# A change to a kernel

A Trainium2 kernel in raw Bass. Each change is traced through the code before it is run; then its result is given, and at the end why.

## The inputs

From the reference program:

~~~python
kernel_name = 'mk_recurrent_d2_jaxref_r8_f7e1cc'
~~~

The reference program's inputs, by name, type and shape:

~~~text
L0_attn_x: float32 [4, 256, 256]
L0_attn_Wq: float32 [256, 256]
L0_attn_Wk: float32 [256, 256]
L0_attn_Wv: float32 [256, 256]
L0_attn_Wo: float32 [256, 256]
L0_ffn_router_weight: float32 [16, 256]
L0_ffn_router_bias: float32 [16]
L0_ffn_gate_up_proj: float32 [16, 256, 512]
L0_ffn_gate_up_proj_bias: float32 [16, 512]
L0_ffn_down_proj: float32 [16, 256, 256]
L0_ffn_down_proj_bias: float32 [16, 256]
L1_attn_Wqk: float32 [256, 256]
L1_attn_bqk: float32 [256]
L1_attn_Wv: float32 [256, 256]
L1_attn_bv: float32 [256]
L1_attn_Wu: float32 [256, 256]
L1_attn_bu: float32 [256]
L1_attn_Wo: float32 [256, 256]
L1_attn_bo: float32 [256]
L1_attn_ln_g: float32 [256]
L1_attn_ln_b: float32 [256]
L1_ffn_router_w: float32 [256, 32]
L1_ffn_w_gate: float32 [32, 256, 96]
L1_ffn_w_up: float32 [32, 256, 96]
L1_ffn_w_down: float32 [32, 96, 256]
L1_ffn_ws_gate: float32 [256, 512]
L1_ffn_ws_up: float32 [256, 512]
L1_ffn_ws_down: float32 [512, 256]
~~~

## The kernel

This version passes the check below. Parts that the changes do not touch are left out, as marked.

~~~python
import concourse.bass as bass
from concourse import mybir
from contextlib import ExitStack
P = 128
D = 256
KD = D // P
TOK = 1024
NTT = TOK // P
TOPK = 4
HEADS, DH = 16, 16
BATCH, SEQ = 4, 256
HALF = 8
# ... lines 13 to 16 left out
LIMIT, ALPHA = 7.0, 1.702
EPS = 1e-5
PARTS = 2.0 ** 15
HALF_ROWS = P // 2
# ... lines 21 to 23 left out
NT0, NT1 = tiles_needed(E0, P), tiles_needed(E1, HALF_ROWS)
C_ID, C_IOTA, C_TOK, C_MASK, C_TRI, C_BD, C_PMOD, C_PART, C_HALF, C_END = (0, 128, 256, 264, 520, 648, 776, 777, 778, 779)
# ... lines 26 to 39 left out
    for w, scale in ((0, -np.float32(DH) ** -0.5), (1, np.float32(1.0))):
# ... lines 41 to 46 left out
def build_program(nc, x, consts, wqkv0, wo0, wr0, rb0, gub0, dnb0, gu0, dn0,
# ... lines 48 to 51 left out
    with ctx:
        def sb(name, shape, dt=f32):
            return ctx.enter_context(nc.sbuf_tensor(name, shape, dt))
# ... lines 55 to 57 left out
        ys_dram = [nc.dram_tensor(f"sorted_rows{n}", (nt * P, D), f32, kind="Internal").ap()
                   for n, nt in ((0, NT0), (1, NT1))]
        cst = sb("cst", [P, C_END])
        ident = cst[:, C_ID:C_ID + P]
# ... lines 62 to 67 left out
        maskz = cst[:, C_MASK:C_MASK + 2 * P]
# ... lines 69 to 72 left out
        ones_e = sb("ones_e", [P, E1])
        big = sb("experts", [P, E0 * KD * 2 * F0 + E0 * KD * D])
# ... lines 75 to 96 left out
        att = sb("att", [P, 8192])
        til = sb("til", [P, 5120])
# ... lines 99 to 102 left out
        heads_qk = [big[:, at:at + 4096].rearrange("p (w q t) -> p w q t", w=2, q=4) for at in (4096, 8192)]
# ... lines 104 to 111 left out
        xg = til[:, 0:1024].rearrange("p (s n) -> p s n", s=4)
        xgT = til[:, 1024:1536].rearrange("p (s k t) -> p s k t", s=2, k=KD)
        gbuf = til[:, 1536:2048].rearrange("p (s n) -> p s n", s=2)
        ubuf = til[:, 2048:2560].rearrange("p (s n) -> p s n", s=2)
        sig = til[:, 2560:3072].rearrange("p (s n) -> p s n", s=2)
        hT = til[:, 3584:4096].rearrange("p (s k t) -> p s k t", s=2, k=KD)
        ybuf = til[:, 4096:5120].rearrange("p (s n) -> p s n", s=4)
        xgT1 = til[:, 1024:2048].rearrange("p (s c k t) -> p s c k t", s=2, c=2, k=KD)
        rows_h = til[:, 2048:2560].rearrange("p (s c n) -> p s c n", s=2, c=2)
        sig1 = til[:, 2560:3072].rearrange("p (s c n) -> p s c n", s=2, c=2)
        hT1 = til[0:F1, 3584:4096].rearrange("p (s c t) -> p s c t", s=2, c=2)
        xn_free = xn[:, :, :].rearrange("p t n -> p (t n)")
        gu_second = [xn_free[:, n * 384:(n + 1) * 384] for n in range(4)]
# ... lines 125 to 131 stand in the diff
        shs = til[:, 2048:3072].rearrange("p (s t) -> p s t", s=2)
        a1T = til[:, 3072:3584].rearrange("p (s k t) -> p s k t", s=2, k=KD)
        fbuf = til[:, 3584:4096].rearrange("p (s n) -> p s n", s=2)
        fsig = til[:, 512:1536].rearrange("p (s n) -> p s n", s=4)
        rou = sb("rou", [P, 3584])
        ohs = [a.bitcast(bf16) for a in (big[:, 15360:15616], rou[:, 0:512])]
        sl4 = rou[:, 512:1536]
        amat = rou[:, 1536:3584].bitcast(fp16).rearrange("p (i h n j) -> p i h n j", i=NTT, h=2, j=2)
# ... lines 140 to 182 left out
        wtile = sb("wtile", [P, NT1])
        stk = sb("stk", [P, 2, 2, SEQ])
        ost = stk[:, 0, :, 0:P]
        wbs = [a.bitcast(fp16)
# ... lines 187 to 192 stand in the diff
        ps = ctx.enter_context(nc.psum_tensor("ps", [P, 8, 512], f32))
        psf = ps[:, :, :].rearrange("p b n -> p (b n)")
# ... lines 195 to 207 left out
        class Layer:
            def __init__(self, n):
# ... lines 210 to 224 left out
                self.wexp_out = sem(f"top_exps{n}")
# ... lines 226 to 230 left out
                self.lists = sem(f"lists_owners_weights{n}")
                self.xg_full = [sem(f"gathered{n}_{j}") for j in range(4)]
                self.xgT_done = sem(f"gathered_turned{n}")
                self.xgT_ready = sem(f"xgT_ready{n}")
# ... lines 235 to 257 left out
        L = [Layer(0), Layer(1)]
# ... lines 259 to 286 left out
        def run_tiles(s, stages):
            def slot4(work):
                return lambda t, j: work(t, t % 4)
            run_steps(s.NT, 4, [(lag, every, slot4(work)) for lag, every, work in stages])
# ... lines 291 to 295 left out
        def run_pairs(stages):
            run_steps(BATCH * HEADS // 2, BATCH * HEADS // 2, stages)
# ... lines 298 to 303 left out
        MIXED = (("up", 0), ("up", 1), ("keys", 0), ("up", 2), ("keys", 1), ("queries", 0), ("up", 3), ("keys", 2),
                 ("queries", 1), ("up", 4), ("keys", 3), ("queries", 2), ("up", 5), ("queries", 3))
        def place_head(eng, half, n):
            q, r, f = n // 8, n // 2 % 4, n % 2
            head = HALF * (4 * q + r)
# ... lines 309 to 314 stand in the diff
        def _(sp):
            x_rows = x.rearrange("(t p) d -> p t d", p=P)
# ... lines 317 to 341 left out
            def tile_weight(t):
                if t == 0:
                    sp.wait_ge(L[0].lists, 2)
# ... lines 345 to 350 left out
            def store_tiles(s):
                rows = ys_dram[s.n].rearrange("(t p) d -> t p d", p=P)
                def store(t, j):
                    sp.wait_ge(s.y_ready, t + 1)
                    sp.dma_start(rows[t], ybuf[:, j, :]).then_inc(s.y_stored[j], 16)
                def place_heads(half, k):
                    if k == 0:
                        sp.wait_ge(s_rope, NTT // 2 * (half + 1))
# ... lines 359 to 408 left out
        def _(po):
# ... lines 410 to 446 left out
            def rotate(i):
                at = slice(i % 2 * P, (i % 2 + 1) * P)
# ... lines 449 to 498 left out
        def _(ac):
# ... lines 500 to 502 left out
            def turned(s, i):
                ac.wait_ge(s.xT_done, i + 1)
                ac.activation(s.xnT[:, :, i * P:(i + 1) * P],
                              ps[:, i % 2, 0:D].rearrange("p (k t) -> p k t", k=KD), ACT.Copy).then_inc(s.xnT_ready, 1)
            def narrow(s, i):
                ac.wait_ge(s.nar_done, i + 1)
                to = v_rows[:, i, :] if s.n == 0 else u1r[:, i, :]
                ac.activation(to, ps[:, narrow_bank(s, i), 0:D], ACT.Copy).then_inc(s.nar_read, 1)
            def wide(s, i):
                ac.wait_ge(s.wide_done, i + 1)
                if s.n == 0:
                    ac.activation(qkT[:, i // 4, i % 4 // 2, i % 2, :], ps[:, 4 + i % 4, :], ACT.Copy).then_inc(s.wide_read, 1)
# ... lines 515 to 517 left out
            def top_exp(s):
                ac.wait_ge(s.lg_read, NTT // 2 + 1)
                ac.activation(wraw[:, :, :], wraw[:, :, :], ACT.Exp).then_inc(s.wexp_out, 1)
            def turn_and_project(s):
# ... lines 522 to 541 left out
                for upto in columns:
                    for i in upto:
                        ac.wait_ge(s.eq_ready, i + 1)
                        ac.activation(bmat[:, i, :, 0:s.NT, :], eqt[:, i, :, 0:s.NT, :], ACT.Copy, scale=tokid[:, i:i + 1]).then_inc(s.b_ready, 1)
                    if copied == s.n + 1 and s.n == 1:
                        top_exp(s)
                    wide(s, copied)
# ... lines 549 to 555 stand in the diff
                if i % 4 == 0:
                    ac.wait_ge(s_vst, (2, 8)[i // 4])
                ac.activation(vst[:, i, :, 0:DH], v_rows[:, i, :].rearrange("p (h d) -> p h d", d=DH), ACT.Copy).then_inc(s_vst, 1)
            def tiles(s):
                def turn(t, j):
# ... lines 561 to 567 stand in the diff
                    if p >= 2:
                        ac.wait_ge(s.gu_done, 2 * p - 2)
                    ac.activation(xgT1[:, p % 2, :, :, :], ps[:, p % 2, :].rearrange("p (c k t) -> p c k t", c=2, k=KD), ACT.Copy)\
# ... lines 571 to 577 stand in the diff
                    if p >= 2:
                        ac.wait_ge(s.h_ready, p - 1)
                    ac.activation(sig1[:, p % 2, :, 0:F1], ps[:, 2 + p % 2, 0:4 * F1].rearrange("p (c n) -> p c n", c=2)[:, :, 0:F1], ACT.Silu)\
                      .then_inc(s.sig_ready, 1)
                def copy_down(p):
                    t = 2 * p + 1
                    if p == 0:
                        ac.wait_ge(s_w1, 256)
                        ac.wait_ge(s.lists, 2)
                        ac.wait_ge(s_wo, BATCH)
# ... lines 588 to 594 left out
                    ac.activation(dn_second[t % 4], dn1_sb[:, bass.ds(e * D, D)], ACT.Copy).then_inc(s.dn_copied_act, 1)
                def weigh_two(p):
                    for t in (2 * p, 2 * p + 1):
                        weigh(t, t % 4)
                def weigh(t, j):
                    ac.wait_ge(s.y_done, t + 1 if s.n == 0 else t // 2 * 2 + 2)
                    if t >= 4:
# ... lines 602 to 614 stand in the diff
                        if k == 0:
                            ac.wait_ge(s_rope, NTT // 2 * (half + 1))
                        if 3 * k + 2 < 32:
                            place_head(ac, half, 3 * k + 2)
                def bias_rows(t, j):
                    if t == 14:
                        ac.wait_ge(s.rank_done, 4 + NTT)
                        ac.activation(wt_turned, ps[:, 4, :].bitcast(bf16), ACT.Copy).then_inc(s.wexp_out, 1)
                    if t in (17, 19, 21, 23):
                        b = (t - 17) // 2
                        ac.wait_ge(s.rank_done, 5 + NTT + b)
                        ac.activation(fsum2[:, 2 * b:2 * b + 2, :], ps[:, 5 - b % 2, :].rearrange("p (t n) -> p t n", t=2), ACT.Copy)\
                          .then_inc(s.wexp_out, 1)
                def row_silu(i, j):
                    ac.wait_ge(s_z, i * 3 + 3)
                    vu = rows1[:, 1:3, i, :]
                    ac.activation(vu, vu, ACT.Silu).then_inc(s_e, 1)
                if s.n == 1:
                    ac.wait_ge(s.xn_stored, 16 * NTT)
# ... lines 634 to 641 stand in the diff
                        if g == 0:
                            last_wide(0, 0)
# ... lines 644 to 654 left out
                        weigh_two(2 * g + 1)
                    def silu_rows(g):
# ... lines 657 to 672 stand in the diff
                if p >= 4:
                    ac.wait_ge(s_pv, p // 2 - 1)
                ac.activation(prT[2 * p % 8 + 1], ps[:, 5, 0:3 * P], ACT.Copy).then_inc(s_pTa, 1)
            def attended(n, j):
# ... lines 677 to 679 left out
                ac.activation(otb[:, n % 2 * SEQ:(n % 2 + 1) * SEQ], ps[:, 6, n % 2 * SEQ:(n % 2 + 1) * SEQ], ACT.Copy).then_inc(s_otr, 1)
            def turned0(n, j):
                ac.wait_ge(s_oT, n + 1)
                ac.activation(oTs[:, n % 2, :], ps[:, 7, 0:SEQ], ACT.Copy).then_inc(s_oTr, 1)
            def gate_tanh(b, j):
                ac.wait_ge(s_sum, b + 1)
# ... lines 686 to 693 stand in the diff
            tiles(L[1])
            ac.wait_ge(s_z, 3 * NTT)
            for b in range(BATCH):
                ac.activation(qexp[:, 2 * b:2 * b + 2, :], q1r[:, 2 * b:2 * b + 2, :], ACT.Exp).then_inc(s_qe, 1)
            def shared(n):
# ... lines 699 to 701 left out
                ac.activation(shs[:, n % 2, :], ps[:, n % 2, :], ACT.Silu).then_inc(s_shsig, 1)
# ... lines 703 to 722 left out
            for i in range(NTT):
# ... lines 724 to 731 left out
                ac.activation(fsig[:, i % 4, :], f1r[:, i, :], ACT.Silu).then_inc(L[1].fsig_ready, 1)
        @block.tensor
        def _(pe):
            now = [pe.alloc_register(f"expert_now{j}") for j in range(4)]
            before = [pe.alloc_register(f"expert_before{j}") for j in range(4)]
            def turn(s, i):
# ... lines 738 to 874 left out
            def tiles(s):
# ... lines 876 to 880 left out
                def experts(g, j):
# ... lines 882 to 889 left out
                def turn_two(p):
                    if p >= 2:
                        pe.wait_ge(s.xgT_ready, p - 1)
# ... lines 893 to 898 left out
                def up_two(p):
                    if p >= 2:
                        pe.wait_ge(s.h_ready, p - 1)
                    pe.wait_ge(s.xgT_ready, p + 1)
                    w = 2 * F1
                    for c in range(2):
                        t = 2 * p + c
                        at = slice(c * w, (c + 1) * w)
# ... lines 907 to 914 left out
                def turn_h_two(p):
                    if p == 0:
                        pe.wait_ge(s.wide_read, NTT)
                    pe.wait_ge(s.h_ready, p + 1)
# ... lines 919 to 923 left out
                def down_two(p):
                    if p >= 2:
                        pe.wait_ge(s.y_ready, 2 * p - 2)
                    if p == 1:
                        pe.wait_ge(s.lists, 3)
                    pe.wait_ge(s.hT_ready, p + 1)
                    for c in range(2):
                        t = 2 * p + c
                        at = slice(c * D, (c + 1) * D)
                        pe.wait_ge((s.dn_copied, s.dn_copied_act)[c], p + 1)
                        e = expert(t)
                        pe.matmul(ps[0:HALF_ROWS, 6 + p % 2, at], hT1[:, p % 2, c, 0:HALF_ROWS], dn[0:F1, bass.ds(e * D, D)],
                                  start=True, stop=True)
                        mm = pe.matmul(ps[HALF_ROWS:P, 6 + p % 2, at], hT1[:, p % 2, c, HALF_ROWS:P], dn_second[t % 4],
                                       start=True, stop=True)
# ... lines 939 to 948 stand in the diff
                        pe.wait_ge(s.u_ready, t - 1)
                    b0, w = 2 + j % 2, 2 * s.F
                    pe.wait_ge(s.xgT_ready, t + 1)
                    pe.wait_ge(s.w_full[j], (t + (4 - j)) * 4)
                    for m in range(4):
                        for k in range(KD):
                            mm = pe.matmul(ps[:, b0, m * P:(m + 1) * P], gw[:, j, k * w + m * P:k * w + (m + 1) * P],
                                           xgT[:, j % 2, k, :], start=(k == 0), stop=(k == KD - 1))
                    mm.then_inc(s.gu_done, 1)
# ... lines 958 to 965 stand in the diff
                        pe.wait_ge(s_dn0, 80)
# ... lines 967 to 973 stand in the diff
                def bias_rows(t, j):
                    if t == 14:
# ... lines 976 to 979 left out
                    if t in (17, 19, 21, 23):
# ... lines 981 to 983 left out
                        pe.wait_ge(s.wexp_out, 2 + max(b - 1, 0))
# ... lines 985 to 988 left out
                def weights(t, j):
                    for i in (((0, 1, 2), (3, 4), (5, 6, 7), ()), (range(NTT), (), (), ()))[s.n][t] if t < 4 else ():
                        place_weights(s, i)
                def begin(t, j):
                    if t == 0:
                        wide(s, NTT - 1)
                    if t == 1 and s.n == 0:
                        pe.wait_ge(s.wide_read, 6)
                        pe.wait_ge(s_bsp, 1)
                        for m in range(4):
# ... lines 999 to 1008 stand in the diff
                        if g == 0:
                            begin(0, 0)
# ... lines 1011 to 1014 left out
                    def up_four(g):
                        up_two(2 * g)
                        up_two(2 * g + 1)
                        if g == 0:
                            weights(0, 0)
                    def down_four(g):
                        down_two(2 * g)
                        down_two(2 * g + 1)
                    run_double_tiles([(0, experts_of_four), (0, turn_four), (1, turn_h_four), (0, up_four), (1, down_four)])
# ... lines 1024 to 1029 stand in the diff
                    pe.wait_ge(s_heads[1], 16 * 32)
                if n >= 1:
                    pe.wait_ge(s_mx, 8 * n)
                at = n // 4 % 2 * SEQ
# ... lines 1034 to 1040 stand in the diff
            def dense(n, bank):
                for _ in range(n):
                    pe.matmul(ps[:, bank, :], ones_bf[:, :], ones_bf[:, :].unsqueeze(1).broadcast_to([P, 4, P]), start=True, stop=True)
            pe.wait_ge(s_cbf, 1)
            dense(18, 2)
            route(L[0])
# ... lines 1047 to 1058 stand in the diff
                    pe.wait_ge(L[0].y_ready, NT0)
                    pe.wait_ge(s_vst, 6)
# ... lines 1061 to 1083 left out
            def turn_rows(m, j):
# ... lines 1085 to 1098 left out
            def rows_ahead(turns, routers):
                def work(n, j):
                    if 0 in turns:
                        pe.wait_ge(s_mx, 4 * BATCH * HEADS // 2)
                    for i in turns:
                        turn(L[1], i)
# ... lines 1105 to 1111 stand in the diff
            route(L[1])
            tiles(L[1])
# ... lines 1114 to 1131 left out
            def keys_values(b):
                if b == 0:
                    pe.wait_ge(L[1].y_ready, NT1)
# ... lines 1135 to 1186 left out
        def _(ve):
# ... lines 1188 to 1193 left out
            def variances(s, h):
                ve.wait_ge(s_x[h], 16)
                for i in range(4 * h, 4 * h + 4):
                    ins = ve.bn_stats(bnst[:, i, :], xr[:, i, :])
                link(ins)
                for i in range(4 * h, 4 * h + 4):
                    ins = ve.bn_aggr(mv[:, i, :], bnst[:, i, :])
# ... lines 1201 to 1208 left out
            def picks(s, p):
                E = s.E
# ... lines 1211 to 1221 left out
                for i in (2 * p, 2 * p + 1):
                    ins = ve.max(top[:, i, :], lg[:, i, :])
                link(ins)
                for i in (2 * p, 2 * p + 1):
                    ins = ve.max_index(topi[:, i, :], top[:, i, :], lg[:, i, :])
# ... lines 1227 to 1241 left out
            def route(s):
                E, NT = s.E, s.NT
# ... lines 1244 to 1285 left out
                ins = ve.tensor_copy(texi[:, :], ps[:, 3, 384:384 + P])
                if s.n == 0:
                    ins = ve.tensor_scalar(selc[:, :], ps[0:96, 3, 384:384 + NT], pmod[0:96, :], None, ALU.is_equal)
                ins.then_inc(s.lists, 1)
                if s.n == 0:
                    bias_parts()
                ve.wait_ge(s.wexp_out, 1)
# ... lines 1293 to 1312 left out
            def bias_weights(t, j):
# ... lines 1314 to 1328 left out
            def weights(s):
                NT = s.NT
                def weight_columns(i):
                    for h in range(2):
                        ins = ve.tensor_tensor(pairs(s, i)[:, h, :, :].rearrange("p (a t) j -> p a t j", a=3),
                                               eqt[:, i, h, 0:NT, :].unsqueeze(1).broadcast_to([P, 3, NT, 2]),
                                               wq[:, i, h, :, :].unsqueeze(2).broadcast_to([P, 3, NT, 2]), ALU.mult)
                    ins.then_inc(s.ab_ready, 1)
                def work(t, j):
                    for i in ((range(6), (6, 7), ()), (range(NTT), (), ()))[s.n][t] if t < 3 else ():
                        weight_columns(i)
# ... lines 1340 to 1346 stand in the diff
                def bias_columns(t, j):
                    if t == 0:
                        ve.wait_ge(s.bcol_done, 1)
                        picked = ps[:, 5, 0:4 * NT0].rearrange("p (m t) -> p m t", m=4)
                        ve.tensor_copy(bcol[:, 0:2, :], picked[:, 0:2, :])
                        link(ve.tensor_scalar(bcol[:, 2:4, :], picked[:, 2:4, :], 1.0, None, ALU.add))
                def gate(t, j):
# ... lines 1354 to 1357 left out
                    ve.tensor_scalar(g2[:, 1, :], gu[:, 1, :], bcol[:, 1, t:t + 1], LIMIT, ALU.add, ALU.min).then_inc(s.g_ready, 1)
                    ve.tensor_scalar(u2[:, 0, :], gu[:, 2, :], bcol[:, 2, t:t + 1], LIMIT + 1.0, ALU.add, ALU.min)
                    ve.tensor_scalar(u2[:, 1, :], gu[:, 3, :], bcol[:, 3, t:t + 1], LIMIT + 1.0, ALU.add, ALU.min).then_inc(s.u_ready, 1)
                    ve.wait_ge(s.u_ready, t + 1)
                    ve.scalar_tensor_tensor(out=ubuf[:, j % 2, :], in0=ubuf[:, j % 2, :], scalar=1.0 - LIMIT, in1=gbuf[:, j % 2, :],
                                            op0=ALU.max, op1=ALU.mult).then_inc(s.h1_ready, 1)
                    ve.wait_ge(s.h1_ready, t + 1)
# ... lines 1365 to 1372 stand in the diff
                        ve.wait_ge(s.hT_done, p - 1)
                    ve.tensor_tensor(rows_h[:, p % 2, :, 0:F], sig1[:, p % 2, :, 0:F],
                                     ps[:, 2 + p % 2, 0:4 * F].rearrange("p (c n) -> p c n", c=2)[:, :, F:2 * F], ALU.mult).then_inc(s.h_ready, 1)
                def copy_gate_up(p):
                    if p == 0:
                        ve.wait_ge(s_w1, 256)
                        ve.wait_ge(s.lists, 2)
# ... lines 1380 to 1383 left out
                    for t in (2 * p, 2 * p + 1):
# ... lines 1385 to 1387 left out
                        ve.tensor_copy(gu_second[t % 4], gu1_sb[:, bass.ds(e * (KD * 2 * F), KD * 2 * F)]).then_inc(s.gu_copied, 1)
# ... lines 1389 to 1394 left out
                def turned_two(p):
# ... lines 1396 to 1398 left out
                    ve.tensor_copy(hT1[:, p % 2, :, :], ps[0:F, 4 + p % 2, 0:2 * P].rearrange("p (c t) -> p c t", c=2)).then_inc(s.hT_ready, 1)
                def row_bias(w):
                    def work(i, j):
# ... lines 1402 to 1406 left out
                        ve.tensor_tensor(row, row, b768_sb[:, w * D:(w + 1) * D], ALU.add).then_inc(s_z, 1)
                    return work
                def row_shift(i, j):
# ... lines 1410 to 1412 left out
                    ve.tensor_tensor(shift1[i // 4][:, i % 4, :], u1r[:, i, :], lnb_sb[:, :], ALU.mult).then_inc(s_rows, 1)
                def row_gain(i, j):
# ... lines 1415 to 1421 stand in the diff
                        turned_two(2 * g + 1)
                    def first_copies(g):
                        if g == 0:
                            copy_gate_up(0)
                            copy_gate_up(1)
                            weights(s)(0, 0)
# ... lines 1428 to 1443 left out
                    def products(g):
                        if g < NTT:
# ... lines 1446 to 1451 stand in the diff
            rows_normal(L[0], 0, 4, 1)
            variances(L[0], 1)
            rows_normal(L[0], 4, NTT, 2)
            ve.wait_ge(s_cst, 16)
            ve.tensor_copy(tri_bf[:, :], cst[:, C_TRI:C_TRI + P]).then_inc(s_cbf, 1)
            route(L[0])
# ... lines 1458 to 1470 stand in the diff
                    ve.wait_ge(s_pv, p // 2 - 1)
                ve.tensor_copy(prT[2 * p % 8], ps[:, 4, 0:3 * P]).then_inc(s_pTr, 1)
            def scale_rows(n, j):
# ... lines 1474 to 1477 left out
                ve.tensor_tensor(ost.rearrange("p t (h d) -> p t h d", d=DH), o[:, :, :, 0:DH],
                                 rec[:, :, :].unsqueeze(3).broadcast_to([P, 2, HALF, DH]), ALU.mult).then_inc(s_on, 1)
            def row_sums(b, j):
                for c in range(4):
                    ve.wait_ge(s_four[c], 32 * (b + 1))
                rows = slice(2 * b, 2 * b + 2)
                ve.tensor_tensor(fsum[:, rows, :], fsum[:, rows, :], fsum2[:, rows, :], ALU.add).then_inc(s_sum, 1)
            def gate0(b, j):
                ve.wait_ge(s_fe, b + 1)
                ve.scalar_tensor_tensor(out=fsil, in0=ftanh, scalar=1.0, in1=fsum[:, 2 * b:2 * b + 2, :], op0=ALU.add, op1=ALU.mult).then_inc(s_sil, 1)
            def residual(b, j):
                ve.wait_ge(s_sil, b + 1)
                ve.wait_ge(s_wo, b + 1)
                ve.scalar_tensor_tensor(out=fsil, in0=fsil, scalar=0.5, in1=ps[:, 7, :].rearrange("p (t n) -> p t n", t=2),
                                        op0=ALU.mult, op1=ALU.mult).then_inc(s_s, 1)
            def add_residual(b, j):
                ve.wait_ge(s_s, b + 1)
                rows = xr[:, bass.ds(b * 2, 2), :]
                ve.tensor_tensor(rows, rows, fsil, ALU.add).then_inc(s_x1, 1)
            def row_stats(b, j):
                ve.wait_ge(s_x1, b + 1)
                for tt in range(2):
                    ve.bn_stats(bnst[:, bass.ds(b * 2 + tt, 1), :].rearrange("p o n -> p (o n)"),
                                xr[:, bass.ds(b * 2 + tt, 1), :].rearrange("p o n -> p (o n)")).then_inc(s_x1n, 1)
            def row_moments(n):
                t0, t1 = EARLY_ROWS[n]
                ve.wait_ge(s_x1n, t1)
                for i in range(t0, t1):
                    ins = ve.bn_aggr(mv[:, i, :], bnst[:, i, :])
                link(ins)
                ve.tensor_scalar(sd[:, t0:t1], mv[:, t0:t1, 1], EPS, None, ALU.add).then_inc(L[1].ve_ready, 1)
            def rows_ahead(n):
                t0, t1 = EARLY_ROWS[n]
                ve.wait_ge(L[1].sd_ready, n + 1)
                for i in range(t0, t1):
                    ve.tensor_scalar(xn[:, i, :], xr[:, i, :], mv[:, i, 0:1], rstd[:, i:i + 1], ALU.subtract, ALU.mult)\
# ... lines 1514 to 1520 stand in the diff
                       (35, ONCE, lambda n, j: rows_ahead(1)),
                       (36, ONCE, lambda n, j: choices(L[1], 0)), (36, ONCE, lambda n, j: gate0(BATCH - 1, j))])
# ... lines 1523 to 1527 left out
            def elu(b):
# ... lines 1529 to 1531 left out
                ve.scalar_tensor_tensor(out=q1r[:, two, :], in0=q1r[:, two, :], scalar=0.0, in1=qexp[:, two, :],
                                        op0=ALU.max, op1=ALU.add).then_inc(s_row1, 1)
            def shared(n):
                ve.wait_ge(s_shsig, n + 1)
                ve.tensor_tensor(shg[:, n // 4, n % 4, :], shs[:, n % 2, :], ps[:, 2 + n % 2, :], ALU.mult).then_inc(s_shr, 1)
            def combine(i):
# ... lines 1538 to 1540 left out
                ve.tensor_tensor(f1r[:, i, :], four[:, 0, :], four[:, 1, :], ALU.add).then_inc(s_f1, 1)
            elu(0)
            elu(1)
            for what, n in MIXED:
# ... lines 1545 to 1550 left out
                elif what == "keys":
# ... lines 1552 to 1554 left out
                    ve.tensor_tensor(kvb[:, n % 2, :, :], ps[:, 6 + n % 2, 0:D].rearrange("p (g n) -> p g n", g=2),
                                     bdiag.unsqueeze(1).broadcast_to([P, 2, P]), ALU.mult).then_inc(s_kvr, 1)
                else:
                    ve.wait_ge(s_a1, n + 1)
                    for tt in range(2):
                        ins = ve.bn_stats(bnst[:, 2 * n + tt, :], a1r[:, 2 * n + tt, :])
                    if n == BATCH - 1:
                        link(ins)
            for i in range(NTT):
                ins = ve.bn_aggr(mv[:, i, :], bnst[:, i, :])
            link(ins)
            ve.tensor_scalar(sd[:, :], mv[:, :, 1], EPS, None, ALU.add).then_inc(L[1].ve_ready, 1)
# ... lines 1567 to 1570 left out
            def mark(ins):
                chain[0] += 1
                ins.then_inc(s_dve, 1)
# ... lines 1574 to 1578 left out
                done["scale", i] = mark(ve.tensor_tensor(a1r[:, i, :], a1r[:, i, :], u1r[:, i, :], ALU.mult))
# ... lines 1580 to 1611 left out
def kernel(**inputs):
# ... lines 1613 to 1616 left out
    def rows(w):
        return np.ascontiguousarray(w.reshape(-1, P, w.shape[-1]).transpose(1, 0, 2))
    def experts(w):
# ... lines 1620 to 1653 left out
~~~

## The check

Each version is built for the chip and then run in the instruction-level simulator with its race detector on. The run must end, and the outputs must be finite and agree with the reference within bounds. A version can fail by a data race, a semaphore race, a deadlock, NaN or inf, wrong values, a read of memory that it has not written, or a refusal by the build. The simulator fills memory that was never written with NaN and refuses most reads of bytes that still belong to an earlier tile.

## Change 1, to the kernel above

~~~diff
--- before.py
+++ after.py
@@ -125,7 +125,7 @@
         wqkv_free = wqkv_sb[:, :, :].rearrange("p k n -> p (k n)")
         xg1 = [xg[:, n, :] for n in range(4)] + [wqkv_free[:, n * D:(n + 1) * D] for n in range(4)]
         dn_second = [wo0_sb[0:F1, n, :] for n in range(2)] + [xn_free[0:F1, 1536 + n * D:1536 + (n + 1) * D] for n in range(2)]
-        pr = [til[:, 384 * n:384 * (n + 1)] for n in range(6)]
+        pr_more = sb("pr_more", [P, 384])
         prT = [til[:, 384 * n:384 * (n + 1)] for n in range(6, 9)] + [big[:, 14336 + 384 * n:14336 + 384 * (n + 1)] for n in range(5)]
         otb = til[:, 3584:4096]
         shg = big[:, 6144:10240].rearrange("p (h m t) -> p h m t", h=2, m=4)
@@ -187,6 +187,11 @@
                for a in [rou[:, 384 * n:384 * (n + 1)] for n in range(4)] + [til[:, 4096:4480], til[:, 4480:4864]]
                + [stk[:, n, :, :].rearrange("p w t -> p (w t)")[:, 0:384] for n in range(2)]]
         shift1 = (rou[:, 2048:3072].rearrange("p (t n) -> p t n", t=4), stk.rearrange("p a w t -> p (a w) t"))
+        xnT0_free = att[:, 6144:8192]
+        pr_ahead = ([rou[:, 2048 + 384 * n:2048 + 384 * (n + 1)] for n in range(4)]
+                    + [stk[:, 1, :, :].rearrange("p w t -> p (w t)")[:, 0:384], pr_more[:, :]]
+                    + [xn_free[:, 384 * n:384 * (n + 1)] for n in range(5)] + [xnT0_free[:, 384 * n:384 * (n + 1)] for n in range(5)])
+        pr_ring = [til[:, 384 * n:384 * (n + 1)] for n in range(6)] + pr_ahead[8:16]
         mxs = sb("mxs", [P, 6, 2])
         ahead = sb("tables_ahead", [P, 1])
         rec = sb("rec", [P, 2, HALF])
@@ -309,6 +314,15 @@
             eng.dma_start(heads_qk[half][32 * r + HALF * f:32 * r + HALF * (f + 1), :, q, :],
                           qkT[head:head + HALF, half, f, :, :]).then_inc(s_heads[half], 16)
         EARLY_ROWS = ((0, 4), (4, 6), (6, 8))
+        AHEAD = 16
+        AHEAD_TILE = 31
+        AHEAD_BANKS = (1, 4, 5, 7)
+        def probs_of(h):
+            return pr_ahead[h] if h < AHEAD else pr_ring[(h - AHEAD) % len(pr_ring)]
+        def heads_at(t):
+            h = t - AHEAD_TILE - 1
+            return () if h < 0 else (h, h + 1) if t == NT0 - 1 else (h,)
+        assert [h for t in range(NT0) for h in heads_at(t)] == list(range(AHEAD))
         ONCE = BATCH * HEADS // 2
         block = ctx.enter_context(nc.Block())
         @block.sync
@@ -549,7 +563,8 @@
                     copied += 1
                 if s.n == 0:
                     top_exp(s)
-                ac.activation(ahead[:, :], ones_e[:, 0:1], (ACT.Sigmoid, ACT.Silu)[s.n])
+                if s.n == 1:
+                    ac.activation(ahead[:, :], ones_e[:, 0:1], ACT.Silu)
                 for i in range(copied, NTT - 1):
                     wide(s, i)
             def value_columns(i):
@@ -561,7 +576,7 @@
                     ac.wait_ge(s.xgT_done, t + 1)
                     if t >= 2:
                         ac.wait_ge(s.gu_done, t - 1)
-                    ac.activation(xgT[:, j % 2, :, :], ps[:, j % 2, 0:D].rearrange("p (k t) -> p k t", k=KD), ACT.Copy)\
+                    ac.activation(xgT[:, j % 2, :, :], ps[:, 0, 0:D].rearrange("p (k t) -> p k t", k=KD), ACT.Copy)\
                       .then_inc(s.xgT_ready, 1)
                 def turn_two(p):
                     ac.wait_ge(s.xgT_done, 2 * p + 2)
@@ -571,7 +586,7 @@
                       .then_inc(s.xgT_ready, 1)
                 def gate(t, j):
                     ac.wait_ge(s.g_ready, t + 1)
-                    ac.activation(sig[:, j % 2, 0:s.F], gbuf[:, j % 2, :], ACT.Sigmoid, scale=ALPHA)\
+                    ac.activation(sig[:, j % 2, 0:s.F], gbuf[:, j % 2, :], ACT.Tanh, scale=ALPHA / 2)\
                       .then_inc(s.sig_ready, 1)
                 def gate_two(p):
                     ac.wait_ge(s.gu_done, 2 * p + 2)
@@ -602,13 +617,11 @@
                         ac.wait_ge(s.y_stored[j], (t - j) * 4)
                     if t == 0:
                         ac.wait_ge(s.lists, 3)
-                    y = ps[:, 6 + t % 2, 0:D] if s.n == 0 else ps[:, 6 + t // 2 % 2, t % 2 * D:(t % 2 + 1) * D]
+                    y = ps[:, 6, 0:D] if s.n == 0 else ps[:, 6 + t // 2 % 2, t % 2 * D:(t % 2 + 1) * D]
                     ac.activation(ybuf[:, j, :], y, ACT.Copy, scale=wtile[:, t:t + 1])\
                       .then_inc(s.y_ready, 1)
                     if s.n == 0 and (34 <= t < 38 or t >= NT0 - 4):
                         value_columns(t - 34 if t < 38 else t - (NT0 - 8))
-                    if s.n == 0 and t == NT0 - 3:
-                        ac.activation(ahead[:, :], ones_e[:, 0:1], ACT.Exp)
                 def place_heads(t, j):
                     if 15 <= t < 26 or 27 <= t < 38:
                         half, k = t // 27, t - (15, 27)[t // 27]
@@ -634,8 +647,11 @@
                 def last_wide(t, j):
                     if t == 0:
                         wide(s, NTT - 1)
+                def probs_ahead(t, j):
+                    for h in heads_at(t):
+                        probs_of_head(h)
                 if s.n == 0:
-                    run_tiles(s, [(0, 1, turn), (0, 1, last_wide), (4, 1, weigh), (1, 1, gate), (1, 1, place_heads), (2, 1, bias_rows)])
+                    run_tiles(s, [(4, 1, weigh), (0, 1, turn), (0, 1, last_wide), (1, 1, gate), (1, 1, place_heads), (2, 1, bias_rows), (2, 1, probs_ahead)])
                 else:
                     def turn_four(g):
                         turn_two(2 * g)
@@ -657,16 +673,19 @@
                         if g < NTT:
                             row_silu(g, 0)
                     run_double_tiles([(0, turn_four), (1, copy_second), (2, weigh_second), (0, gate_four), (2, silu_rows), (1, weigh_first), (0, copy_first)])
+            def probs_of_head(h):
+                ac.wait_ge(s_mx, h * 2 + 2)
+                for tt, cols in ((0, slice(0, P)), (1, slice(P, 3 * P))):
+                    ins = ac.activation(probs_of(h)[:, cols], probs_of(h)[:, cols], ACT.Exp,
+                                        bias=mxs[:, h % 6, tt:tt + 1], scale=-1.0)
+                ins.then_inc(s_exp, 1)
             turn_and_project(L[0])
             tiles(L[0])
             def probs(half):
                 def work(p, j):
                     h = 2 * p + half
-                    ac.wait_ge(s_mx, h * 2 + 2)
-                    for tt, cols in ((0, slice(0, P)), (1, slice(P, 3 * P))):
-                        ins = ac.activation(pr[h % len(pr)][:, cols], pr[h % len(pr)][:, cols], ACT.Exp,
-                                            bias=mxs[:, h % len(pr), tt:tt + 1], scale=-1.0)
-                    ins.then_inc(s_exp, 1)
+                    if h >= AHEAD:
+                        probs_of_head(h)
                 return work
             def probs_turned_act(p, j):
                 ac.wait_ge(s_pT, 2 * p + 2)
@@ -686,8 +705,8 @@
                 ac.activation(ftanh, fsum[:, 2 * b:2 * b + 2, :], ACT.Tanh, scale=0.5).then_inc(s_fe, 1)
             def turned_rows(*tiles):
                 return lambda n, j: [turned(L[1], i) for i in tiles]
-            run_pairs([(13, 8, lambda b, j: gate_tanh(b, j) if b < BATCH - 1 else None), (1, 1, probs(1)), (2, 1, probs_turned_act),
-                       (8, 4, turned0), (0, 1, probs(0)), (4, 2, attended),
+            run_pairs([(13, 8, lambda b, j: gate_tanh(b, j) if b < BATCH - 1 else None), (-3, 1, probs(1)), (2, 1, probs_turned_act),
+                       (8, 4, turned0), (-4, 1, probs(0)), (4, 2, attended),
                        (33, ONCE, turned_rows(0, 1)), (34, ONCE, turned_rows(2, 3)), (34, ONCE, lambda n, j: gate_tanh(BATCH - 1, j)),
                        (37, ONCE, turned_rows(4, 5))])
             turn_and_project(L[1])
@@ -939,10 +958,10 @@
                         mm.then_inc(s.y_done, 1)
                 def turn(t, j):
                     pe.wait_ge(s.xg_full[j], (t + (4 - j)) * 4)
-                    if t >= 2:
-                        pe.wait_ge(s.xgT_ready, t - 1)
+                    if t >= 1:
+                        pe.wait_ge(s.xgT_ready, t)
                     for k in range(KD):
-                        mm = pe.transpose(ps[:, j % 2, k * P:(k + 1) * P], xg[:, j, k * P:(k + 1) * P], ident)
+                        mm = pe.transpose(ps[:, 0, k * P:(k + 1) * P], xg[:, j, k * P:(k + 1) * P], ident)
                     mm.then_inc(s.xgT_done, 1)
                 def up(t, j):
                     if t >= 2:
@@ -958,8 +977,8 @@
                 def down(t, j):
                     if t == 0:
                         pe.wait_ge(s.wide_read, NTT)
-                    if t >= 2:
-                        pe.wait_ge(s.y_ready, t - 1)
+                    if t >= 1:
+                        pe.wait_ge(s.y_ready, t)
                     if t == 1:
                         pe.wait_ge(s.lists, 3)
                     if t == 0:
@@ -967,7 +986,7 @@
                     pe.wait_ge(s.h_ready, t + 1)
                     e = pe.snap((now if j == 0 else before)[j], min_val=0, max_val=s.E - 1)
                     for k in range(s.KF):
-                        mm = pe.matmul(ps[:, 6 + j % 2, 0:D], hT[0:s.FP, j % 2, k, :],
+                        mm = pe.matmul(ps[:, 6, 0:D], hT[0:s.FP, j % 2, k, :],
                                        dn[0:s.FP, bass.ds(e * (s.KF * D) + k * D, D)],
                                        start=(k == 0), stop=(k == s.KF - 1))
                     mm.then_inc(s.y_done, 1)
@@ -999,10 +1018,10 @@
                             mm = pe.matmul(ps[:, 5, m * NT0:(m + 1) * NT0], gub_bf[:, m * P:(m + 1) * P], selc[:, :], start=True, stop=True)
                         mm.then_inc(s.bcol_done, 1)
                 if s.n == 0:
-                    def first_heads(t, j):
-                        if t == NT0 - 1:
-                            scores(0, 0)
-                    run_tiles(s, [(1, 1, up), (0, 1, turn), (0, 4, experts), (0, 1, begin), (1, 1, weights), (1, 1, bias_rows), (3, 1, first_heads), (3, 1, down)])
+                    def heads_ahead(t, j):
+                        if t >= AHEAD_TILE and (t - AHEAD_TILE) % 4 == 0:
+                            scores((t - AHEAD_TILE) // 4, 0)
+                    run_tiles(s, [(1, 1, up), (0, 1, turn), (0, 4, experts), (0, 1, begin), (1, 1, weights), (1, 1, bias_rows), (3, 1, down), (1, 1, heads_ahead)])
                 else:
                     def turn_four(g):
                         turn_two(2 * g)
@@ -1024,6 +1043,8 @@
             def scores(n, j):
                 if n == 0:
                     pe.wait_ge(s_heads[0], 16 * 32)
+                    pe.wait_ge(L[0].wexp_out, 2 + BATCH)
+                if n == AHEAD // 4:
                     pe.wait_ge(L[0].xgT_ready, NT0)
                     pe.wait_ge(L[0].u_ready, NT0)
                 if n == 8:
@@ -1034,7 +1055,7 @@
                 for tt, cols in ((0, slice(0, P)), (1, slice(P, 3 * P))):
                     for r in range(4):
                         rows = slice(32 * r, 32 * r + DH)
-                        mm = pe.matmul(ps[:, r, cols], heads_qk[n // 8][rows, 0, n % 4, at + tt * P:at + (tt + 1) * P],
+                        mm = pe.matmul(ps[:, AHEAD_BANKS[r] if n < AHEAD // 4 else r, cols], heads_qk[n // 8][rows, 0, n % 4, at + tt * P:at + (tt + 1) * P],
                                        heads_qk[n // 8][rows, 1, n % 4, at:at + (tt + 1) * P], start=True, stop=True)
                         if tt == 1:
                             mm.then_inc(s_sc, 1)
@@ -1047,12 +1068,14 @@
             tiles(L[0])
             pe.wait_ge(s_small1, 48)
             def turn_probs(p, j):
+                if p == 0:
+                    pe.wait_ge(s_mx, 2 * AHEAD)
                 for h in (2 * p, 2 * p + 1):
                     pe.wait_ge(s_exp, h + 1)
                     if p >= 1:
                         pe.wait_ge((s_pTr, s_pTa)[h % 2], p)
                     for n in range(3):
-                        mm = pe.transpose(ps[:, 4 + h % 2, n * P:(n + 1) * P], pr[h % len(pr)][:, n * P:(n + 1) * P], ident)
+                        mm = pe.transpose(ps[:, 4 + h % 2, n * P:(n + 1) * P], probs_of(h)[:, n * P:(n + 1) * P], ident)
                     mm.then_inc(s_pT, 1)
             def attend(n, j):
                 if n == 0:
@@ -1105,7 +1128,7 @@
                     for i in routers:
                         router(L[1], i)
                 return work
-            run_pairs([(0, 2, lambda n, j: scores(n, j) if n >= 1 else None), (2, 1, turn_probs), (8, 4, turn_rows),
+            run_pairs([(-4, 2, lambda n, j: scores(n, j) if n >= AHEAD // 4 else None), (2, 1, turn_probs), (8, 4, turn_rows),
                        (13, 8, project0(0)), (13, 8, project0(1)), (7, 4, turn_back), (4, 2, attend),
                        (33, ONCE, rows_ahead((0, 1), ())), (34, ONCE, rows_ahead((2, 3), ())), (35, ONCE, rows_ahead((), (0, 1))),
                        (36, ONCE, rows_ahead((), (2, 3))), (37, ONCE, rows_ahead((4, 5), (4, 5)))])
@@ -1340,7 +1363,7 @@
                     if t == (3, 2)[s.n]:
                         ve.wait_ge(s.rank_done, 3 + NTT)
                         link(ve.tensor_reduce(wtile[:, 0:NT], ps[:, 7, D:D + 3 * NT].rearrange("p (a t) -> p t a", a=3), AX.X, ALU.add))
-                        ve.tensor_scalar(wtile[:, 0:NT], wtile[:, 0:NT], 1.0 / PARTS, None, ALU.mult).then_inc(s.lists, 1)
+                        ve.tensor_scalar(wtile[:, 0:NT], wtile[:, 0:NT], (0.5 / PARTS, 1.0 / PARTS)[s.n], None, ALU.mult).then_inc(s.lists, 1)
                 return work
             def tiles(s):
                 F = s.F
@@ -1365,8 +1388,8 @@
                     ve.wait_ge(s.sig_ready, t + 1)
                     if t >= 2:
                         ve.wait_ge(s.y_done, t - 1)
-                    ve.tensor_tensor(hT[:, j % 2, :, :], ubuf[:, j % 2, :].rearrange("p (m t) -> p m t", m=2),
-                                     sig[:, j % 2, :].rearrange("p (m t) -> p m t", m=2), ALU.mult).then_inc(s.h_ready, 1)
+                    ve.scalar_tensor_tensor(out=hT[:, j % 2, :, :], in0=sig[:, j % 2, :].rearrange("p (m t) -> p m t", m=2), scalar=1.0,
+                                            in1=ubuf[:, j % 2, :].rearrange("p (m t) -> p m t", m=2), op0=ALU.add, op1=ALU.mult).then_inc(s.h_ready, 1)
                 def gate_two(p):
                     ve.wait_ge(s.sig_ready, p + 1)
                     if p >= 2:
@@ -1415,7 +1438,12 @@
                     ve.wait_ge(s_rows, 2 * i + 1)
                     ve.tensor_tensor(u1r[:, i, :], u1r[:, i, :], lng_sb, ALU.mult).then_inc(s_rows, 1)
                 if s.n == 0:
-                    run_tiles(s, [(1, 1, bias_columns), (1, 1, gate), (0, 1, weights(s)), (0, 1, bias_weights)])
+                    def heads_ahead(t, j):
+                        if t == AHEAD_TILE + 3:
+                            ve.wait_ge(s_rope, NTT)
+                        for h in heads_at(t):
+                            smallest_of_head(h)
+                    run_tiles(s, [(1, 1, bias_columns), (1, 1, gate), (0, 1, weights(s)), (0, 1, bias_weights), (1, 1, heads_ahead)])
                 else:
                     def turned_four(g):
                         turned_two(2 * g)
@@ -1446,6 +1474,17 @@
                             row_shift(g, 0)
                             row_gain(g, 0)
                     run_double_tiles([(0, first_copies), (1, turned_four), (0, gate_four), (0, copy_four), (1, biases), (3, products)])
+            def smallest_of_head(h):
+                ve.wait_ge(s_sc, h + 1)
+                if h >= 6:
+                    ve.wait_ge(s_exp, h - 5)
+                if h >= AHEAD + 6:
+                    ve.wait_ge(s_pT, h - len(pr_ring) + 1)
+                bank = AHEAD_BANKS[h % 4] if h < AHEAD else h % 4
+                for tt, cols in ((0, slice(0, P)), (1, slice(P, 3 * P))):
+                    ve.tensor_tensor_reduce(out=probs_of(h)[:, cols], in0=ps[:, bank, cols], in1=maskz[:, (1 - tt) * P:2 * P],
+                                            scale=1.0, scalar=3.0e38, op0=ALU.add, op1=ALU.min,
+                                            accum_out=mxs[:, h % 6, tt:tt + 1]).then_inc(s_mx, 1)
             link(ve.memset(ones_e[:, :], 1.0))
             ve.memset(ones_bf[:, :], 1.0).then_inc(s_cbf, 1)
             variances(L[0], 0)
@@ -1458,13 +1497,8 @@
             tiles(L[0])
             def smallest(p, j):
                 for h in (2 * p, 2 * p + 1):
-                    ve.wait_ge(s_sc, h + 1)
-                    if h >= len(pr):
-                        ve.wait_ge(s_pT, h - len(pr) + 1)
-                    for tt, cols in ((0, slice(0, P)), (1, slice(P, 3 * P))):
-                        ve.tensor_tensor_reduce(out=pr[h % len(pr)][:, cols], in0=ps[:, h % 4, cols], in1=maskz[:, (1 - tt) * P:2 * P],
-                                                scale=1.0, scalar=3.0e38, op0=ALU.add, op1=ALU.min,
-                                                accum_out=mxs[:, h % len(pr), tt:tt + 1]).then_inc(s_mx, 1)
+                    if h >= AHEAD:
+                        smallest_of_head(h)
             def probs_turned(p, j):
                 ve.wait_ge(s_pT, 2 * p + 1)
                 if p >= 4:
@@ -1514,7 +1548,7 @@
                       .then_inc(L[1].xn_ready, 1)
             def first(work):
                 return lambda b, j: work(b, j) if b < BATCH - 1 else None
-            run_pairs([(0, 1, smallest), (2, 1, probs_turned), (13, 8, first(gate0)), (17, 8, row_stats), (13, 8, residual), (15, 8, add_residual),
+            run_pairs([(-4, 1, smallest), (2, 1, probs_turned), (13, 8, first(gate0)), (17, 8, row_stats), (13, 8, residual), (15, 8, add_residual),
                        (7, 4, scale_rows), (12, 8, first(row_sums)),
                        (30, ONCE, lambda n, j: row_moments(0)), (32, ONCE, lambda n, j: rows_ahead(0)),
                        (33, ONCE, lambda n, j: row_moments(1)), (33, ONCE, lambda n, j: row_sums(BATCH - 1, j)),
~~~

### Trace

1. Diff in order.
- `pr` is dropped and `pr_more` [P,384] is added.
- `pr_ahead` has 16 slots: four in rou[2048:3584], one in stk[:,1], `pr_more`, five in `xn_free`, five in att[6144:8064]. `pr_ring` is six til slots plus `pr_ahead[8:16]`, 14 in all.
- `AHEAD`, `AHEAD_TILE`, `AHEAD_BANKS`, `probs_of`, `heads_at` and an assert are added.
- ACT: the table warm-ups change, `turn` reads bank 0, `gate` uses Tanh, `weigh` reads bank 6 and moves first, `probs_ahead` is added, and probs lags become -4/-3.
- PE: `turn` uses bank 0, `down` uses bank 6, `heads_ahead` is added, `scores` gets new waits and banks, `turn_probs` waits `s_mx`, scores lag becomes -4.
- VE: the wtile scale is halved for layer 0, hT becomes (sig+1)*u, and `heads_ahead` and `smallest_of_head` are added, with lag -4.

2. Does the assert hold? The last tile gives h = NT0-33 and NT0-32, so it needs NT0 = 47. 4096 picks give 32 full tiles, and 16 experts add 15, which makes 47. `tiles_needed` is left out, but `HEADS`-sized expert data in `big` (8192 words of down weights at KD*D = 512 each) fits 16 experts. Heads 0..15 fall on t = 32..46, with 14 and 15 together at 46.

3. Single bank 0. PE `turn(t)` now waits `xgT_ready >= t`, so ACT has copied tile t-1 out. ACT `turn(t)` waits `xgT_done t+1`. At step 36 PE does up(35), needing xgT_ready 36 from ACT step 35, then turn(36). No cycle arises. xgT still has two slots, guarded by `gu_done, t - 1`.

4. Single bank 6. `down(t)` waits `y_ready >= t`, which is weigh(t-1). PE runs down(33) at step 36. ACT runs weigh(32) first at step 36, and it waits y_done 33 from PE step 35. Start-up: down(0) at step 3 waits wide_read 8, met by last_wide at ACT step 0. weigh(0) at step 4 waits lists 3, which VE gives at step 3 after gate(2). gate(2) needs y_done 1, from PE step 3. down(1) at step 4 waits y_ready 1. It moves.

5. Ahead scores on PE: t = 31, 35, 39, 43, at steps 32, 36, 40, 44, each after down(step-3). scores(1) at step 36 waits s_mx 8, which is VE heads 0..3. Head 3 runs at VE step 36 after gate(35). gate(35) needs gu_done 36 (PE up(35), earlier in the same step), sig_ready 36 (ACT step 36) and y_done 34 (down(33), issued before scores(1)). This would be a cycle if `heads_ahead` stood before `down`, but it stands after. scores(3) at step 44 waits s_mx 24, head 11, t = 43, step 44, with the same pattern.

6. ACT side: probs_ahead has lag 2, so head h at t runs one step after VE. Head 1 waits s_mx 4 from VE step 34. VE head 6 (step 39) waits s_exp 1. Head 15 (step 47) waits s_exp 10, head 9, at ACT step 43. The last two run at ACT step 48 with s_mx 32. Slot `h % 6` of mxs is rewritten after s_exp h-5, exactly the head h-6 that used it.

7. PSUM banks 1, 4, 5, 7 while tiles run. Up uses 2 and 3, turn 0, down 6. Bias rows used 4 and 5 until t = 23. The wexp_out increments are top_exp 1, t = 14 one, then four, so 6 = `2 + BATCH`, meaning ACT has read the last one. Bank 5 bcol was read by VE at t = 0. Bank 7 columns from D were reduced before lists 3, which down(1) waits for. Bank 7 is no longer written by down. Four row tiles write four different banks, so the Trainium skill's PSUM rule about different row tiles in one bank is kept.

8. Hand-over to banks 0..3: scores(4) waits s_mx 32, xgT_ready 47 and u_ready 47, covering bank 1, bank 0 and banks 2/3. `turn_probs` writes 4 and 5; its new wait `s_mx, 2 * AHEAD` covers heads in those banks. Bank 7 users follow that wait on PE. Bank 6 is guarded by `y_ready, NT0`.

9. Do negative lags skip work? `run_steps` is left out. With steps from 0, item u+4 starts at 4, so items 0..3 would be lost, but only p >= 8 and n >= 4 have any work. p = 8 comes at step 4 and scores(4) at step 4. Either form of the loop gives the same instructions.

10. Ring in steady state. VE step u handles heads 2u+8 and 2u+9. The latter needs s_exp 2u+4, and ACT through step u-1 has given 2u+7. It needs s_pT 2u-4, and PE turn_probs at step u-1 (p = u-3) has given 2u-4. Scores n at step 2n-4 waits heads below 4n, done at VE step 2n-5. ACT order: step u does probs(1) head 2u+7, then probs(0) head 2u+8, ascending, so the s_exp counts mean what they say.

11. Slot identities. Head 22 uses ring slot 6 = pr_ahead[8], last held by head 8; wait s_pT 9. Head 30 reuses head 16's slot; wait 17. Heads 16..21 write til[0:2304] only after s_sc 17, hence after scores(4) and its xgT/u waits, so the expert buffers are done. prT in til[2304:3456] is written after s_pT, after s_mx 32, after VE gate(46).

12. Memory under the ahead slots. rou[2048:3584] was amat, used for early ranking. sl4 and ohs end at 1536. stk and the upper part may be rope scratch. VE waits s_rope NTT at t = 34, before heads 2 and 4; heads 0 and 1 come after sig_ready 33, and ACT waited s_rope 8 at t = 27, so they are ordered too. `ost` is stk[:,0], disjoint from stk[:,1]. xn of layer 0 is spent after its store and transposes; layer 1 rewrites it at step 32. The last heads there are 52..54, turned by step 29, and VE waited s_pT 55 in probs_turned(27). att[6144:8064] last holds heads 53..57, turned at step 30, while L[1] rows turn at step 33. Where `fsum2`, `vst` and rope scratch lie is left out and cannot be closed.

13. Are the heads in place early? scores(0) at step 32 waits 512 on s_heads[0]. ACT places its part of half 0 at t = 15..25, and the issuers need nothing from PE step 32. Half 1 is used only from n = 8 on.

14. Arithmetic: sigmoid(a g) = (tanh(a g/2)+1)/2. hT carries a factor 2 and wtile carries 0.5 for layer 0 only. Down bias goes through wt_turned, and its source in `bias_weights` is left out. It is per token, while wtile is per sorted row, so halving should not reach it. `scalar_tensor_tensor` takes two SBUF inputs starting at partition 0, which is legal.

15. `probs_of_head` and `smallest_of_head` are defined before `tiles(L[0])` is called. `pr_more` adds 1536 bytes, and the total cannot be formed. mxs, bias and Exp operands keep their forms.

16. Nothing printed breaks. The riskiest new access is VE writing probabilities into rou, stk, xn and att while tiles still run. The printed closers are `ve.wait_ge(s_rope, NTT)` and `ve.wait_ge(s_pT, h - len(pr_ring) + 1)`. What remains is an unseen alias, which would show as a race or wrong values. The forecast is a pass.

Verdict before the run: it passes the check (chance of passing: 79 in 100).

### Result

The version passed the check. It also gave the right result on a Trainium2 chip.

## Why change 1 passed

A near version failed with a data race:

~~~text
PsumBankConflict: PSUM bank conflict (core 0): Activation READ(ps) and the earlier PE WRITE(ps) both use PSUM bank 6, partitions 0-31, and nothing orders them: the earlier instruction is PE instruction #212 and engine Activation is only synchronized with PE instructions through #210.
Prior Instruction I-3432 :  PE Matmult out=[dt.float32@ps_set+3328:[[4096, 128], [1, 256]]] in=[dt.float32@experts_set:R[PE_tmp_3430][[24576, 128], [1, 256]], dt.float32@til_set+3968:[[5120, 128], [1, 128]]] start_tensor_calc=False stop_tensor_calc=True tile_size=(128, 128) tile_position=(0, 0)  update:S[down_done0]++1
[cut]
~~~

From that version to this one (the hunks that bear on the fault; 3 others are left out):

~~~diff
--- before.py
+++ after.py
@@ -618,5 +618,5 @@
                     if t == 0:
                         ac.wait_ge(s.lists, 3)
-                    y = ps[:, 6, t % 2 * D:(t % 2 + 1) * D] if s.n == 0 else ps[:, 6 + t // 2 % 2, t % 2 * D:(t % 2 + 1) * D]
+                    y = ps[:, 6, 0:D] if s.n == 0 else ps[:, 6 + t // 2 % 2, t % 2 * D:(t % 2 + 1) * D]
                     ac.activation(ybuf[:, j, :], y, ACT.Copy, scale=wtile[:, t:t + 1])\
                       .then_inc(s.y_ready, 1)
@@ -978,6 +978,6 @@
                     if t == 0:
                         pe.wait_ge(s.wide_read, NTT)
-                    if t >= 2:
-                        pe.wait_ge(s.y_ready, t - 1)
+                    if t >= 1:
+                        pe.wait_ge(s.y_ready, t)
                     if t == 1:
                         pe.wait_ge(s.lists, 3)
@@ -987,5 +987,5 @@
                     e = pe.snap((now if j == 0 else before)[j], min_val=0, max_val=s.E - 1)
                     for k in range(s.KF):
-                        mm = pe.matmul(ps[:, 6, j % 2 * D:(j % 2 + 1) * D], hT[0:s.FP, j % 2, k, :],
+                        mm = pe.matmul(ps[:, 6, 0:D], hT[0:s.FP, j % 2, k, :],
                                        dn[0:s.FP, bass.ds(e * (s.KF * D) + k * D, D)],
                                        start=(k == 0), stop=(k == s.KF - 1))
~~~

The narrowest place is PSUM bank 6. Before the change, `down` alternated between banks 6 and 7, so `y_ready >= t - 1` was enough. Bank 7 now serves scores taken ahead, and every layer 0 tile's down product lands in bank 6. `pe.wait_ge(s.y_ready, t)` holds `down(t)` until ACT has finished `weigh(t-1)`. In the other direction, `y_done >= t + 1` holds `weigh(t)` until the product is complete.

The near version also used bank 6 only, in two column halves, but kept `y_ready >= t - 1`. `down(t)` could then write one half while `weigh(t-1)` read the other. The message shows this writer: offset 3328 is 6*512 + 256, the odd half. `til_set+3968` is 3584 + 256 + 128, which is `hT` slot 1, k = 1. The update is `down_done0`. The Activation reader is likely `weigh` of the preceding even tile; its tile is not printed.

The deciding rule is stated by the message and by the Trainium skill's PSUM page: two engines must be ordered per bank and quadrant, even at disjoint columns. The page reports that such overlap raises `PSUM_COLLISION` on the chip. The near version on a chip: not run.

The trace in hindsight. The forecast was right. Step 4 decided it: `down(t)` waits for `weigh(t-1)`, and the start-up does not deadlock. Step 3 does the same for bank 0.

Step 12 is false where it says "the last heads there are 52..54". Ring indices 6 to 8 lie in `xn_free`, and (h - 16) % 14 puts heads 50..52 there last. Head 53 is already in `xnT0_free`. The later wait still covers them.

Step 16 ranked the early probability slots as riskiest, not the shared bank. It also names the `s_pT` wait as a closer for those early writes, but that wait applies only from head 22 (`h >= AHEAD + 6`), so it does not guard heads 0..15. VE writes masked scores there, and ACT turns them into exponentials.

Step 2 (`tiles_needed`), step 9 (`run_steps`), step 12 (aliases of `fsum2`, `vst` and rope scratch), step 14 (`bias_weights`) and step 15 (the space total) rested on left-out lines. The pass and the correct chip result show no failure from any of them.

To carry over. When tiles that alternated between two PSUM banks are folded into one, recount each writer's wait on the reader for a depth of one, because the Trainium skill's collision rule goes by bank and quadrant and separate columns do not help.
